# A change to a kernel

A Trainium2 kernel in Tile for eight cores. Each change is traced through the code before it is run; then its result is given, and at the end why.

## The inputs

From the reference program:

~~~python
kernel_name = 'mk_seq_preln_d1_jaxref_r8_932339'
~~~

The reference program's inputs, by name, type and shape, before any split over the cores:

~~~text
L0_attn_x: bfloat16 [2, 1024, 128]
L0_attn_W_spin: bfloat16 [128, 128]
L0_attn_b_spin: bfloat16 [128]
L0_attn_W_global: bfloat16 [128, 128]
L0_attn_W_J: bfloat16 [128, 128]
L0_attn_beta: bfloat16 [1]
L0_ffn_gate_w: bfloat16 [8, 128]
L0_ffn_w1: bfloat16 [8, 128, 256]
L0_ffn_w2: bfloat16 [8, 256, 128]
L0_ffn_w3: bfloat16 [8, 128, 256]
~~~

## The kernel

This version passes the check below.

~~~python
import math
import concourse.bass as bass
from concourse import mybir
from concourse.libnrt import PhysicalAddress, get_dma_mask_from_physical, logical_to_physical_core_id
ACT = mybir.ActivationFunctionType
ALU = mybir.AluOpType
AX = mybir.AxisListType
ET = mybir.EngineType
BF = mybir.dt.bfloat16
F32 = mybir.dt.float32
I32 = mybir.dt.int32
GROUPS = [list(range(8))]
NK, D, NQ, E, H = 1024, 128, 256, 8, 256
EPS = 1e-5
LIM = 50.0
ORDER = """
bn0 bn1 ag0 bn3 ag1 bn2 ve0 ag3 w2624:0 Tw ag2 bn5 pw0 Bmm ve1 WT bn7 Bs bn6 pw1 ag7 w384:4 Hmm nmr0 Amb ag6 n1_ n0_
Tg ve3 bn4 Hs pw3 nmr1 ag5 betaf w128:0 F0 ag4 n3_ n2_ ve2 xT0 TT pw2 nmr3 w576:1 F1 n7_ Amm n6_ GWm SG1 xT1 AT n4_ V0
GW n5_ F3 ST00 sq sk0 F2 xT3 ST10 xT2 EX00 NR MF nm V1 EX10 ST01 mf fl ST11 sk1 EX01 SG2 PV00 sg w256:3 PV01 EX11 IF
rec0 PV10 fd0 PV11 th0 rec1 rs0 fd1 b20 th1 a20 LOAD v20 rs1 p20 b21 a21 n20 v21 w3648:0 T20 p21 x2T0 w704:0 U100 n21
L0 U300 si00 mx0 T21 U101 df0 x2T1 U102 tg0 mk0 hs00 L1 U113 dn0 rc0 U110 mx1 si01 wg0 m300 df1 U112 e10 mk1 G00 tg1
e20 si02 G01 dn1 e30 U103 gm00 si12 U111 rc1 wn0 U301 wg1 gm01 si03 D00 G10 hs01 y00 G11 gm10 U302 si10 m301 U303 gs11
m302 U311 U310 si11 gm11 D02 hs11 m303 D01 U312 hs10 y01 U313 m311 m312 D03 si13 hs13 o0 D12 m310 D11 m313 D10 e11 D13
e21 e31 o1
""".split()
BANK = dict(
    item.split("=")
    for item in """
Bp=1 Tp=0 Hp=2 Gp=4 tp0=5 tp1=6 tp2=4 tp3=2 Ap=3 ST00=5 ST01=1 ST10=6 ST11=4 nrm=3 V0=1 V1=2 gw=7 mfp=7 sgp=0 zp0=5
xp0=7 lp0=2 gb00=2 gb01=1 h100=6 h300=1 yq0=2 h101=4 h301=5 Y=4 h102=5 h302=1 h103=4 h303=5 zp1=3 xp1=0 lp1=3 gb10=0
gb11=4 h110=6 h310=0 h111=3 h311=6 h112=0 h312=1 h113=7 h313=3
""".split()
)
ON = dict(
    item.split("=")
    for item in """
gm11=ACT m300=POOL m301=POOL m310=ACT m311=POOL m313=ACT mf=DVE n0=ACT n3=ACT n6=ACT raw00=1 sg=ACT sk1=DVE xT0=DVE
xT1=DVE xT2=DVE xT3=DVE
""".split()
)
FREE_BANKS = "0123"
def input_shard_spec():
    return {"L0_attn_x": ("core_a", None, None)}
def kernel(tc, ins, outs):
    nc = tc.nc
    PE, DVE, SC, PL, SP = nc.tensor, nc.vector, nc.scalar, nc.gpsimd, nc.sync
    ENG = {"DVE": DVE, "ACT": SC, "POOL": PL}
    x = ins["L0_attn_x"][0]
    out = outs[0]
    with (
        tc.tile_pool(name="sb", bufs=1) as cp,
        tc.tile_pool(name="ps", bufs=1, space=bass.MemoryType.PSUM) as pp,
    ):
        def sb(name, shape, dt=F32):
            return cp.tile(shape, dt, name=name)
        xr = x.rearrange("(c p t) d -> c p t d", c=4, p=128)
        xo = x.rearrange("(c t p) d -> c p t d", c=4, p=128)
        xb = sb("xb", [128, 8, D], BF)
        for arm in tc.SwitchCoreId([ET.SP], n=128):
            own = arm.logical % 4
            for c in range(4):
                SP.dma_start(out=xb[:, 2 * c : 2 * c + 2, :], in_=(xr if c else xo)[(own + c) % 4])
        W = sb("W", [128, D], BF)
        Wg = sb("Wg", [128, D], BF)
        WJ = sb("WJ", [128, D], BF)
        bcol = sb("bcol", [128, 1], BF)
        beta = sb("beta", [128, 1], BF)
        gw = sb("gw", [8, D], BF)
        w1 = sb("w1", [128, E, H], BF)
        w3 = sb("w3", [128, E, H], BF)
        w2 = sb("w2", [128, E, 2, D], BF)
        SP.dma_start(out=bcol[:], in_=ins["L0_attn_b_spin"].rearrange("(p o) -> p o", o=1))
        SP.dma_start(out=Wg[:], in_=ins["L0_attn_W_global"][:, :])
        SP.dma_start(out=gw[:], in_=ins["L0_ffn_gate_w"][:, :])
        SP.dma_start(out=beta[:], in_=ins["L0_attn_beta"].rearrange("(o p) -> o p", o=1).to_broadcast([128, 1]))
        SP.dma_start(out=w1[:], in_=ins["L0_ffn_w1"].rearrange("e d h -> d e h"))
        SP.dma_start(out=w3[:], in_=ins["L0_ffn_w3"].rearrange("e d h -> d e h"))
        SP.dma_start(out=w2[:], in_=ins["L0_ffn_w2"].rearrange("e (p c) d -> p e c d", c=2))
        ones = sb("ones", [128, 512], BF)
        ident = sb("ident", [128, 128], BF)
        nident = sb("nident", [128, 128], BF)
        ident2 = sb("ident2", [128, 128], BF)
        scratch = sb("scratch", [128, 1])
        epst = sb("epst", [128, 1])
        nhalf = sb("nhalf", [128, 2])
        ybuf = nc.dram_tensor("ybuf", [8, 2, 128, D], BF)
        osb = sb("osb", [128, 2, D], BF)
        st, mv, ve, rstd, nmr = sb("st", [128, 8, 6]), sb("mv", [128, 8, 2]), sb("ve", [128, 8]), sb("rstd", [128, 8]), sb("nmr", [128, 8])
        xn = sb("xn", [128, 8, D], BF)
        xnT = sb("xnT", [128, NK], BF)
        sk = sb("sk", [128, 8, D + 1], BF)
        AT = sb("AT", [128, NQ], BF)
        sq = sb("sq", [128, NQ], BF)
        nmax = sb("nmax", [128, 1])
        flag = sb("flag", [128, 1], I32)
        Bs, Hs, WT = sb("Bs", [128, D], BF), sb("Hs", [128, D], BF), sb("WT", [128, D], BF)
        TT = sb("TT", [128, D + 8], BF)
        WgT, gwT = TT[:, 0:D], TT[:, D : D + 8]
        GW = sb("GW", [128, D], BF)
        betaf = sb("betaf", [128, 1])
        mx, mxb = sb("mx", [128, 2, 2]), sb("mxb", [128, 2], BF)
        PT = sb("PT", [128, 2, 8, 128], BF)
        mf = sb("mf", [128, 1], BF)
        sg = sb("sg", [128, 2, D])
        h, th, fld = sb("h", [128, 2, D]), sb("th", [128, 2, D]), sb("fld", [128, 2, D])
        rden = sb("rden", [128, 2])
        st2, mv2, ve2, rs2 = sb("st2", [128, 2, 6]), sb("mv2", [128, 2, 2]), sb("ve2", [128, 2]), sb("rs2", [128, 2])
        x2 = sb("x2", [128, 2, D], BF)
        x2T = sb("x2T", [128, 2, 128], BF)
        sl = sb("sl", [128, 2, 4, 4, 128], BF)
        hh = sb("hh", [128, 2, 4, 4, 128], BF)
        h3s = sb("h3s", [128, 2, 4, 4, 128], BF)
        top, df, tg, dn, ee, mk = (sb(n, [128, 2, 8]) for n in ("top", "df", "tg", "dn", "ee", "mk"))
        es = sb("es", [128, 2])
        wgt = sb("wgt", [128, 2, 8], BF)
        wgn = sb("wgn", [128, 2, 8])
        xg = sb("xg", [128, 2, E, 128], BF)
        gs = sb("gs", [128, 2, E, 128], BF)
        acc = sb("acc", [128, 2, D])
        live = {}
        def ps(name, shape=(128, 512), dt=F32):
            if name not in live:
                live[name] = pp.tile(list(shape), dt, tag=f"bank{BANK[name]}", name=name)
            return live[name]
        def evac(name, dst, src, scale=1.0):
            if ON.get(name, "ACT") == "ACT":
                SC.activation(out=dst, in_=src, func=ACT.Copy, scale=scale)
            elif scale == 1.0:
                DVE.tensor_copy(out=dst, in_=src)
            else:
                DVE.tensor_scalar(out=dst, in0=src, scalar1=scale, scalar2=None, op0=ALU.mult)
        stages = {}
        def stage(name):
            def put(fn):
                stages[name] = fn
                return fn
            return put
        def filler(cols, bank):
            wt = pp.tile([128, 512], F32, tag=f"bank{bank}", name="warm")
            while cols > 0:
                PE.matmul(wt[:, 0 : min(512, cols)], lhsT=ones[:, 0:128], rhs=ones[:, 0 : min(512, cols)], start=True, stop=True)
                cols -= 512
        def q4(ap):
            return ap.rearrange("p (f q) -> p f q", f=4)
        @stage("Bmm")
        def _():
            PE.matmul(ps("Bp")[:, 0:D], lhsT=WJ[:], rhs=W[:], start=True, stop=True)
        @stage("Bs")
        def _():
            evac("Bs", Bs[:], ps("Bp")[:, 0:D])
        @stage("Tw")
        def _():
            PE.transpose(ps("Tp", [128, D], BF)[:], W[:], ident[:])
        @stage("WT")
        def _():
            evac("WT", WT[:], ps("Tp")[:])
        @stage("Hmm")
        def _():
            PE.matmul(ps("Hp", [128, D])[:], lhsT=W[:], rhs=Bs[:], start=True, stop=True)
        @stage("Hs")
        def _():
            evac("Hs", Hs[:], ps("Hp")[:])
        @stage("Tg")
        def _():
            gp = ps("Gp", [128, D + 8], BF)
            PE.transpose(gp[:, 0:D], Wg[:], ident[:])
            PE.transpose(gp[:, D : D + 8], gw[:], ident[0:8, 0:8])
        @stage("TT")
        def _():
            evac("TT", TT[:], ps("Gp")[:])
        @stage("GWm")
        def _():
            PE.matmul(ps("gw", [128, D])[:], lhsT=W[:], rhs=WgT, start=True, stop=True)
        @stage("GW")
        def _():
            evac("GW", GW[:], ps("gw")[:])
        @stage("betaf")
        def _():
            SC.activation(out=betaf[:], in_=beta[:], func=ACT.Copy)
        def ln1(t):
            @stage(f"bn{t}")
            def _():
                DVE.bn_stats(out=st[:, t, :], in_=xb[:, t, :])
            @stage(f"ag{t}")
            def _():
                DVE.bn_aggr(out=mv[:, t, :], in_=st[:, t, :])
            @stage(f"n{t}_")
            def _():
                on = ON.get(f"n{t}", "DVE")
                if on == "ACT":
                    SC.activation(
                        out=xn[:, t, :], in_=xb[:, t, :], func=ACT.Identity, scale=rstd[:, t : t + 1],
                        bias=nmr[:, t : t + 1],
                    )
                else:
                    ENG[on].tensor_scalar(
                        out=xn[:, t, :], in0=xb[:, t, :], scalar1=mv[:, t, 0:1], scalar2=rstd[:, t : t + 1],
                        op0=ALU.subtract, op1=ALU.mult,
                    )
        def ln1_pair(c):
            s2 = slice(2 * c, 2 * c + 2)
            @stage(f"ve{c}")
            def _():
                DVE.tensor_scalar(out=ve[:, s2], in0=mv[:, s2, 1], scalar1=EPS, scalar2=None, op0=ALU.add)
            @stage(f"pw{c}")
            def _():
                PL.tensor_tensor(out=rstd[:, s2], in0=ve[:, s2], in1=nhalf[:], op=ALU.pow)
            @stage(f"nmr{c}")
            def _():
                DVE.scalar_tensor_tensor(
                    out=nmr[:, s2], in0=mv[:, s2, 0], scalar=-1.0, in1=rstd[:, s2], op0=ALU.mult, op1=ALU.mult
                )
            @stage(f"F{c}")
            def _():
                tp = ps(f"tp{c}", [128, 2 * D], BF)
                for i in range(2):
                    PE.transpose(tp[:, i * D : (i + 1) * D], xn[:, 2 * c + i, :], ident[:])
            @stage(f"xT{c}")
            def _():
                evac(f"xT{c}", xnT[:, c * 256 : (c + 1) * 256], ps(f"tp{c}")[:])
        for t in range(8):
            ln1(t)
        for c in range(4):
            ln1_pair(c)
        @stage("Amb")
        def _():
            PE.matmul(ps("Ap", [128, NQ])[:], lhsT=Bs[:], rhs=bcol[:].to_broadcast([128, NQ]), start=True, stop=False)
        @stage("Amm")
        def _():
            PE.matmul(ps("Ap")[:], lhsT=Hs[:], rhs=xnT[:, 0:NQ], start=False, stop=True)
        @stage("AT")
        def _():
            evac("AT", AT[:], ps("Ap")[:], scale=1.0 / math.sqrt(D))
        @stage("sq")
        def _():
            ENG[ON.get("sq", "DVE")].tensor_tensor(out=sq[:], in0=AT[:], in1=AT[:], op=ALU.mult)
        @stage("NR")
        def _():
            PE.matmul(ps("nrm", [128, NQ])[:], lhsT=ones[:, 0:128], rhs=sq[:], start=True, stop=True)
        @stage("nm")
        def _():
            DVE.tensor_reduce(out=nmax[:], in_=ps("nrm")[:], axis=AX.X, op=ALU.max)
        @stage("fl")
        def _():
            DVE.tensor_scalar(out=flag[:], in0=nmax[:], scalar1=LIM * LIM / D, scalar2=None, op0=ALU.is_gt)
        def scoresT(bank, t, b, stop):
            for i in range(4):
                kt = 4 * b + i
                PE.matmul(
                    bank[:, i * 128 : (i + 1) * 128], lhsT=xnT[:, kt * 128 : (kt + 1) * 128],
                    rhs=AT[:, t * 128 : (t + 1) * 128], start=(i == 0), stop=(stop and i == 3), skip_group_check=True,
                )
        def expo(bank, t, b):
            SC.activation(out=PT[:, t, 4 * b : 4 * b + 4, :], in_=q4(bank[:]), func=ACT.Exp)
        def pv(zp, t, b):
            for kt in range(4 * b, 4 * b + 4):
                PE.matmul(zp[:], lhsT=PT[:, t, kt, :], rhs=sk[:, kt, :], start=(kt == 0), stop=(kt == 7))
        def attention(t):
            for b in range(2):
                stages[f"ST{t}{b}"] = lambda t=t, b=b: scoresT(ps(f"ST{t}{b}"), t, b, True)
                stages[f"EX{t}{b}"] = lambda t=t, b=b: expo(ps(f"ST{t}{b}"), t, b)
                stages[f"PV{t}{b}"] = lambda t=t, b=b: pv(ps(f"zp{t}", [128, D + 1]), t, b)
            @stage(f"rec{t}")
            def _():
                DVE.reciprocal(out=rden[:, t : t + 1], in_=ps(f"zp{t}")[:, D : D + 1])
            @stage(f"fd{t}")
            def _():
                DVE.scalar_tensor_tensor(
                    out=fld[:, t, :], in0=ps(f"zp{t}")[:, 0:D], scalar=rden[:, t : t + 1], in1=sg[:, t, :],
                    op0=ALU.mult, op1=ALU.add,
                )
            @stage(f"th{t}")
            def _():
                SC.activation(out=th[:, t, :], in_=fld[:, t, :], func=ACT.Tanh, scale=betaf[:])
            @stage(f"rs{t}")
            def _():
                DVE.tensor_tensor(out=h[:, t, :], in0=th[:, t, :], in1=xb[:, t, :], op=ALU.add)
            @stage(f"b2{t}")
            def _():
                DVE.bn_stats(out=st2[:, t, :], in_=h[:, t, :])
            @stage(f"a2{t}")
            def _():
                DVE.bn_aggr(out=mv2[:, t, :], in_=st2[:, t, :])
            @stage(f"v2{t}")
            def _():
                DVE.tensor_scalar(out=ve2[:, t : t + 1], in0=mv2[:, t, 1:2], scalar1=EPS, scalar2=None, op0=ALU.add)
            @stage(f"p2{t}")
            def _():
                PL.tensor_tensor(out=rs2[:, t : t + 1], in0=ve2[:, t : t + 1], in1=nhalf[:, 0:1], op=ALU.pow)
            @stage(f"n2{t}")
            def _():
                DVE.tensor_scalar(
                    out=x2[:, t, :], in0=h[:, t, :], scalar1=mv2[:, t, 0:1], scalar2=rs2[:, t : t + 1],
                    op0=ALU.subtract, op1=ALU.mult,
                )
            @stage(f"T2{t}")
            def _():
                PE.transpose(ps(f"xp{t}", [128, 128], BF)[:], x2[:, t, :], ident[:])
            @stage(f"x2T{t}")
            def _():
                if ON.get(f"x2T{t}", "DVE") == "DVE":
                    DVE.tensor_copy(out=x2T[:, t, :], in_=ps(f"xp{t}")[:])
                else:
                    SC.activation(out=x2T[:, t, :], in_=ps(f"xp{t}")[:], func=ACT.Copy)
        for t in range(2):
            attention(t)
        def values(g):
            @stage(f"V{g}")
            def _():
                vp = ps(f"V{g}", [128, 4, D])
                for i in range(4):
                    kt = 4 * g + i
                    PE.matmul(vp[:, i, :], lhsT=xnT[:, kt * 128 : (kt + 1) * 128], rhs=WT[:], start=True, stop=True)
            stages[f"sk{g}"] = lambda: evac(f"sk{g}", sk[:, 4 * g : 4 * g + 4, 0:D], ps(f"V{g}")[:])
        for g in range(2):
            values(g)
        @stage("MF")
        def _():
            mp = ps("mfp", [128, 1])
            for kt in range(8):
                PE.matmul(mp[:], lhsT=xn[:, kt, :], rhs=ones[:, 0:1], start=(kt == 0), stop=(kt == 7))
        @stage("mf")
        def _():
            evac("mf", mf[:], ps("mfp")[:], scale=1.0 / NK)
        @stage("SG1")
        def _():
            sp = ps("sgp", [128, 2, D])
            for t in range(2):
                PE.matmul(
                    sp[:, t, :], lhsT=xnT[:, t * 128 : (t + 1) * 128], rhs=WT[:], start=(t == 0), stop=False,
                    skip_group_check=True,
                )
                for rhs in (WgT, ident2[:]):
                    PE.matmul(
                        sp[:, t, :], lhsT=bcol[:].to_broadcast([128, 128]), rhs=rhs, start=False, stop=False,
                        skip_group_check=True,
                    )
        @stage("SG2")
        def _():
            sp = ps("sgp")
            for t in range(2):
                PE.matmul(
                    sp[:, t, :], lhsT=mf[:].to_broadcast([128, 128]), rhs=GW[:], start=False, stop=True,
                    skip_group_check=True,
                )
        @stage("sg")
        def _():
            if ON.get("sg", "DVE") == "DVE":
                DVE.tensor_copy(out=sg[:], in_=ps("sgp")[:])
            else:
                SC.activation(out=sg[:], in_=ps("sgp")[:], func=ACT.Copy)
        @stage("LOAD")
        def _():
            SC.activation(out=scratch[:], in_=epst[:], func=ACT.Silu)
        def safe_softmax():
            for t in range(2):
                banks = [pp.tile([128, 512], F32, tag=f"bank{FREE_BANKS[i]}", name="Ss") for i in range(2)]
                for hf in range(2):
                    PE.matmul(
                        banks[hf][:], lhsT=AT[:, t * 128 : (t + 1) * 128], rhs=xnT[:, hf * 512 : (hf + 1) * 512],
                        start=True, stop=True,
                    )
                    DVE.tensor_reduce(out=mx[:, t, hf : hf + 1], in_=banks[hf][:], axis=AX.X, op=ALU.max)
                DVE.tensor_tensor(out=mxb[:, t : t + 1], in0=mx[:, t, 0:1], in1=mx[:, t, 1:2], op=ALU.max)
                for b in range(2):
                    bank = pp.tile([128, 512], F32, tag=f"bank{FREE_BANKS[b]}", name="STs")
                    scoresT(bank, t, b, False)
                    PE.matmul(
                        q4(bank[:]), lhsT=mxb[:, t : t + 1].to_broadcast([128, 128]),
                        rhs=nident[:].unsqueeze(1).to_broadcast([128, 4, 128]), start=False, stop=True,
                        skip_group_check=True,
                    )
                    expo(bank, t, b)
            for b in range(2):
                pv(ps("zp0"), 0, b)
        def router(t):
            @stage(f"L{t}")
            def _():
                PE.matmul(ps(f"lp{t}", [128, 8])[:], lhsT=x2T[:, t, :], rhs=gwT, start=True, stop=True)
            @stage(f"mx{t}")
            def _():
                DVE.max(out=top[:, t, :], in_=ps(f"lp{t}")[:])
            @stage(f"df{t}")
            def _():
                DVE.tensor_scalar(
                    out=df[:, t, :], in0=ps(f"lp{t}")[:], scalar1=top[:, t, 0:1], scalar2=None, op0=ALU.subtract
                )
            @stage(f"mk{t}")
            def _():
                DVE.tensor_scalar(
                    out=mk[:, t, :], in0=ps(f"lp{t}")[:], scalar1=top[:, t, 1:2], scalar2=2.0, op0=ALU.is_ge, op1=ALU.mult
                )
            @stage(f"tg{t}")
            def _():
                SC.activation(out=tg[:, t, :], in_=df[:, t, :], func=ACT.Tanh, scale=0.5)
            @stage(f"dn{t}")
            def _():
                DVE.tensor_scalar(
                    out=dn[:, t, :], in0=tg[:, t, :], scalar1=-1.0, scalar2=1.0, op0=ALU.mult, op1=ALU.add
                )
            @stage(f"rc{t}")
            def _():
                DVE.reciprocal(out=dn[:, t, :], in_=dn[:, t, :])
            @stage(f"wg{t}")
            def _():
                DVE.scalar_tensor_tensor(
                    out=wgt[:, t, :], in0=dn[:, t, :], scalar=0.5, in1=mk[:, t, :], op0=ALU.subtract, op1=ALU.mult
                )
            @stage(f"e1{t}")
            def _():
                DVE.tensor_scalar(
                    out=ee[:, t, :], in0=dn[:, t, :], scalar1=2.0, scalar2=-1.0, op0=ALU.mult, op1=ALU.add
                )
            @stage(f"e2{t}")
            def _():
                DVE.tensor_reduce(out=es[:, t : t + 1], in_=ee[:, t, :], axis=AX.X, op=ALU.add)
            @stage(f"e3{t}")
            def _():
                DVE.reciprocal(out=es[:, t : t + 1], in_=es[:, t : t + 1])
            @stage(f"wn{t}")
            def _():
                DVE.tensor_scalar(out=wgn[:, t, :], in0=wgt[:, t, :], scalar1=es[:, t : t + 1], scalar2=None, op0=ALU.mult)
        raw = [[p for p in range(4) if ON.get(f"raw{t}{p}") == "1"] for t in range(2)]
        first = {}
        def gates(t, g):
            es4 = [e for p in (2 * g, 2 * g + 1) if p not in raw[t] for e in (2 * p, 2 * p + 1)]
            if not es4:
                return
            n = len(es4)
            sl4 = slice(es4[0], es4[0] + n)
            on = ON.get(f"gm{t}{g}", "DVE")
            @stage(f"G{t}{g}")
            def _():
                gb = ps(f"gb{t}{g}", [128, 4, 128])
                for i, e in enumerate(es4):
                    PE.matmul(
                        gb[:, i, :], lhsT=wgt[:, t, e : e + 1].to_broadcast([128, 128]), rhs=ident[:], start=True, stop=True
                    )
            @stage(f"gs{t}{g}")
            def _():
                SC.activation(out=gs[:, t, sl4, :], in_=ps(f"gb{t}{g}")[:, 0:n, :], func=ACT.Copy)
            @stage(f"gm{t}{g}")
            def _():
                (PL if on == "POOL" else DVE).tensor_tensor(
                    out=xg[:, t, sl4, :], in0=ps(f"gb{t}{g}")[:, 0:n, :] if on == "DVE" else gs[:, t, sl4, :],
                    in1=x2T[:, t, :].unsqueeze(1).to_broadcast([128, n, 128]), op=ALU.mult,
                )
        def mm_up(hp, w, t, p, rhs):
            for i in range(2):
                for c in range(2):
                    PE.matmul(hp[:, 2 * i + c, :], lhsT=w[:, 2 * p + i, c::2], rhs=rhs(2 * p + i), start=True, stop=True)
        def pair(t, p):
            on = ON.get(f"m3{t}{p}", "DVE")
            @stage(f"U1{t}{p}")
            def _():
                mm_up(ps(f"h1{t}{p}", [128, 4, 128]), w1, t, p, lambda e: x2T[:, t, :])
            @stage(f"si{t}{p}")
            def _():
                SC.activation(out=sl[:, t, p], in_=ps(f"h1{t}{p}")[:], func=ACT.Silu)
            @stage(f"U3{t}{p}")
            def _():
                mm_up(
                    ps(f"h3{t}{p}", [128, 4, 128]), w3, t, p,
                    (lambda e: x2T[:, t, :]) if p in raw[t] else (lambda e: xg[:, t, e, :]),
                )
            @stage(f"hs{t}{p}")
            def _():
                SC.activation(out=h3s[:, t, p], in_=ps(f"h3{t}{p}")[:], func=ACT.Copy)
            @stage(f"m3{t}{p}")
            def _():
                (PL if on == "POOL" else DVE).tensor_tensor(
                    out=hh[:, t, p], in0=ps(f"h3{t}{p}")[:] if on == "DVE" else h3s[:, t, p], in1=sl[:, t, p], op=ALU.mult
                )
            @stage(f"D{t}{p}")
            def _():
                for i in range(2):
                    for c in range(2):
                        e = 2 * p + i
                        if p in raw[t]:
                            y = ps(f"yq{t}", [128, 4, D])[:, 2 * raw[t].index(p) + i, :]
                            key, start = f"yq{t}", f"yq{t}" not in first
                        else:
                            y = ps("Y", [128, 2, D])[:, t, :]
                            key, start = "Y", "Y" not in first
                        first[key] = True
                        PE.matmul(
                            y, lhsT=hh[:, t, p, 2 * i + c, :], rhs=w2[:, e, c, :], start=start, stop=(c == 1),
                            skip_group_check=True,
                        )
        def gated_sum(t):
            todo = [e for p in raw[t] for e in (2 * p, 2 * p + 1)]
            for i, e in enumerate(todo):
                @stage(f"y{t}{e}")
                def _(i=i, e=e):
                    DVE.scalar_tensor_tensor(
                        out=acc[:, t, :], in0=ps(f"yq{t}")[:, i, :], scalar=wgn[:, t, e : e + 1],
                        in1=acc[:, t, :] if i else h[:, t, :], op0=ALU.mult, op1=ALU.add,
                    )
            @stage(f"o{t}")
            def _():
                DVE.scalar_tensor_tensor(
                    out=osb[:, t, :], in0=ps("Y")[:, t, :], scalar=es[:, t : t + 1],
                    in1=acc[:, t, :] if todo else h[:, t, :], op0=ALU.mult, op1=ALU.add,
                )
        for t in range(2):
            router(t)
            for g in range(2):
                gates(t, g)
            for p in range(4):
                pair(t, p)
            gated_sum(t)
        with tc.manual_schedule(engines={ET.PE, ET.DVE, ET.Activation, ET.Pool}):
            PL.dma_start(out=W[:], in_=ins["L0_attn_W_spin"][:, :])
            PL.dma_start(out=WJ[:], in_=ins["L0_attn_W_J"][:, :])
            DVE.memset(ones[:], 1.0)
            DVE.memset(epst[:], 0.0)
            PL.affine_select(
                out=ident[:], in_=ones[:, 0:128], pattern=[[-1, 128]], compare_op=ALU.is_equal,
                fill=0.0, base=0, channel_multiplier=1,
            )
            SC.activation(out=scratch[:], in_=epst[:], func=ACT.Exp)
            DVE.memset(nhalf[:], -0.5)
            DVE.memset(sk[:, :, D : D + 1], 1.0)
            DVE.tensor_scalar(out=nident[:], in0=ident[:], scalar1=-1.0, scalar2=None, op0=ALU.mult)
            DVE.tensor_scalar(out=ident2[:], in0=ident[:], scalar1=2.0, scalar2=None, op0=ALU.mult)
            for name in ORDER:
                if name == "IF":
                    unsafe = nc.values_load(
                        flag[0:1, 0:1], engines=[ET.PE, ET.DVE, ET.Activation], min_val=0, max_val=1,
                        skip_runtime_bounds_check_because="a comparison gives 0 or 1",
                    )
                    with tc.If(unsafe > 0):
                        safe_softmax()
                elif name[0] == "w" and ":" in name:
                    cols, bank = name[1:].split(":")
                    filler(int(cols), bank)
                else:
                    stages[name]()
        with tc.collective(replica_groups=GROUPS, shared_outs=[ybuf[:, :, :, :]], sems=2) as cc:
            for arm in tc.SwitchCoreId([ET.Pool], n=128):
                rank = arm.logical % 8
                if rank == 0:
                    total = 0
                    for r in range(1, 8):
                        src = logical_to_physical_core_id(arm.logical + r, arm.node_id_4)
                        total += bin(get_dma_mask_from_physical(src, arm.pa.phys)).count("1")
                    cc.wait_entry_barrier(synchronizes=[ybuf[:, :, :, :]])
                    for t in range(2):
                        cc.wait_inc(cc.sems[t], total, acquire=[ybuf[:, t, :, :]])
                else:
                    dst = logical_to_physical_core_id(arm.logical - rank, arm.node_id_4)
                    pa = PhysicalAddress.from_phys(dst, node_id=arm.node_id_4)
                    for t in range(2):
                        cc.remote_dma(
                            ybuf[rank, t, :, :], osb[:, t, :], remote_sem=cc.sems[t], pid=pa.pnc,
                            routing_id=pa.rid, dma_engine_mask=get_dma_mask_from_physical(arm.pa.phys, dst),
                        )
        orow = out.rearrange("b n d -> (b n) d").rearrange("(r t p) d -> r t p d", r=8, p=128)
        for arm in tc.SwitchCoreId([ET.SP], n=128):
            if arm.logical % 8 == 0:
                SP.dma_start(out=orow[0].rearrange("t p d -> p t d"), in_=osb[:])
                for t in range(2):
                    SP.dma_start(out=orow[1:8, t], in_=ybuf[1:8, t, :, :])
~~~

## The check

Each version is built for the chip and then run in the instruction-level simulator with its race detector on. The run must end, and the outputs must be finite and agree with the reference within bounds. A version can fail by a data race, a semaphore race, a deadlock, NaN or inf, wrong values, a read of memory that it has not written, or a refusal by the build. The simulator fills memory that was never written with NaN and refuses most reads of bytes that still belong to an earlier tile. Tile gives a tile its slot at its first write; tiles of one tag take their slots in the order in which the code first writes them, while other ready work may be reordered; a deadlock over slots is found when the kernel is built. The race detector takes semaphore waits and drains, with what follows from them, as order. Queue order serves between TensorE's matmuls and transposes, except in the row-tile case below; on another engine it does not order a compute instruction's write after an earlier compute instruction's read, whatever the distance. It also counts as data races, when nothing orders them, two engines on one PSUM bank and 32-partition quadrant, reads included; two matmuls from different row tiles of one tiling mode into one bank and quadrant; and two Pool instructions in which different Q7 cores both read or both write the same 16 partitions, the cores being counted from each operand's start partition. A wait on an engine's compute instruction covers its earlier compute instructions. Most reads of SBUF or PSUM bytes last written under another tensor's name are refused, padding included.

## Change 1, to the kernel above

~~~diff
--- before.py
+++ after.py
@@ -15,8 +15,8 @@
 LIM = 50.0
 ORDER = """
 bn0 bn1 ag0 bn3 ag1 bn2 ve0 ag3 w2624:0 Tw ag2 bn5 pw0 Bmm ve1 WT bn7 Bs bn6 pw1 ag7 w384:4 Hmm nmr0 Amb ag6 n1_ n0_
-Tg ve3 bn4 Hs pw3 nmr1 ag5 betaf w128:0 F0 ag4 n3_ n2_ ve2 xT0 TT pw2 nmr3 w576:1 F1 n7_ Amm n6_ GWm SG1 xT1 AT n4_ V0
-GW n5_ F3 ST00 sq sk0 F2 xT3 ST10 xT2 EX00 NR MF nm V1 EX10 ST01 mf fl ST11 sk1 EX01 SG2 PV00 sg w256:3 PV01 EX11 IF
+Tg ve3 bn4 Hs pw3 nmr1 ag5 betaf w128:0 F0 ag4 n3_ n2_ ve2 xT0 TT pw2 nmr3 w576:1 F1 n7_ Amm n6_ GWm xT1 AT n4_ V0 GW
+n5_ F3 ST00 sq sk0 F2 xT3 ST10 xT2 EX00 NR MF nm V1 EX10 ST01 mf fl ST11 sk1 EX01 SG1 SG2 PV00 sg w256:3 PV01 EX11 IF
 rec0 PV10 fd0 PV11 th0 rec1 rs0 fd1 b20 th1 a20 LOAD v20 rs1 p20 b21 a21 n20 v21 w3648:0 T20 p21 x2T0 w704:0 U100 n21
 L0 U300 si00 mx0 T21 U101 df0 x2T1 U102 tg0 mk0 hs00 L1 U113 dn0 rc0 U110 mx1 si01 wg0 m300 df1 U112 e10 mk1 G00 tg1
 e20 si02 G01 dn1 e30 U103 gm00 si12 U111 rc1 wn0 U301 wg1 gm01 si03 D00 G10 hs01 y00 G11 gm10 U302 si10 m301 U303 gs11
@@ -59,7 +59,7 @@
         for arm in tc.SwitchCoreId([ET.SP], n=128):
             own = arm.logical % 4
             for c in range(4):
-                SP.dma_start(out=xb[:, 2 * c : 2 * c + 2, :], in_=(xr if c else xo)[(own + c) % 4])
+                SP.dma_start(out=xb[:, 2 * c : 2 * c + 2, :], in_=xr[(own + c) % 4])
         W = sb("W", [128, D], BF)
         Wg = sb("Wg", [128, D], BF)
         WJ = sb("WJ", [128, D], BF)
@@ -73,6 +73,9 @@
         SP.dma_start(out=Wg[:], in_=ins["L0_attn_W_global"][:, :])
         SP.dma_start(out=gw[:], in_=ins["L0_ffn_gate_w"][:, :])
         SP.dma_start(out=beta[:], in_=ins["L0_attn_beta"].rearrange("(o p) -> o p", o=1).to_broadcast([128, 1]))
+        xq = sb("xq", [128, 2, D], BF)
+        for arm in tc.SwitchCoreId([ET.SP], n=128):
+            SP.dma_start(out=xq[:], in_=xo[arm.logical % 4])
         SP.dma_start(out=w1[:], in_=ins["L0_ffn_w1"].rearrange("e d h -> d e h"))
         SP.dma_start(out=w3[:], in_=ins["L0_ffn_w3"].rearrange("e d h -> d e h"))
         SP.dma_start(out=w2[:], in_=ins["L0_ffn_w2"].rearrange("e (p c) d -> p e c d", c=2))
@@ -81,6 +84,7 @@
         nident = sb("nident", [128, 128], BF)
         ident2 = sb("ident2", [128, 128], BF)
         scratch = sb("scratch", [128, 1])
+        opened = sb("opened", [128, 1])
         epst = sb("epst", [128, 1])
         nhalf = sb("nhalf", [128, 2])
         ybuf = nc.dram_tensor("ybuf", [8, 2, 128, D], BF)
@@ -88,6 +92,8 @@
         st, mv, ve, rstd, nmr = sb("st", [128, 8, 6]), sb("mv", [128, 8, 2]), sb("ve", [128, 8]), sb("rstd", [128, 8]), sb("nmr", [128, 8])
         xn = sb("xn", [128, 8, D], BF)
         xnT = sb("xnT", [128, NK], BF)
+        xnq = xnT[:, 0:NQ].rearrange("d (t p) -> d p t", t=2)
+        xqT = sb("xqT", [128, 2, 128], BF)
         sk = sb("sk", [128, 8, D + 1], BF)
         AT = sb("AT", [128, NQ], BF)
         sq = sb("sq", [128, NQ], BF)
@@ -227,7 +233,7 @@
             PE.matmul(ps("Ap", [128, NQ])[:], lhsT=Bs[:], rhs=bcol[:].to_broadcast([128, NQ]), start=True, stop=False)
         @stage("Amm")
         def _():
-            PE.matmul(ps("Ap")[:], lhsT=Hs[:], rhs=xnT[:, 0:NQ], start=False, stop=True)
+            PE.matmul(ps("Ap")[:], lhsT=Hs[:], rhs=xnq, start=False, stop=True)
         @stage("AT")
         def _():
             evac("AT", AT[:], ps("Ap")[:], scale=1.0 / math.sqrt(D))
@@ -274,7 +280,7 @@
                 SC.activation(out=th[:, t, :], in_=fld[:, t, :], func=ACT.Tanh, scale=betaf[:])
             @stage(f"rs{t}")
             def _():
-                DVE.tensor_tensor(out=h[:, t, :], in0=th[:, t, :], in1=xb[:, t, :], op=ALU.add)
+                DVE.tensor_tensor(out=h[:, t, :], in0=th[:, t, :], in1=xq[:, t, :], op=ALU.add)
             @stage(f"b2{t}")
             def _():
                 DVE.bn_stats(out=st2[:, t, :], in_=h[:, t, :])
@@ -324,10 +330,11 @@
             evac("mf", mf[:], ps("mfp")[:], scale=1.0 / NK)
         @stage("SG1")
         def _():
+            PL.tensor_copy(out=xqT[:].rearrange("d t p -> d (t p)").rearrange("d (p t) -> d p t", t=2), in_=xnq)
             sp = ps("sgp", [128, 2, D])
             for t in range(2):
                 PE.matmul(
-                    sp[:, t, :], lhsT=xnT[:, t * 128 : (t + 1) * 128], rhs=WT[:], start=(t == 0), stop=False,
+                    sp[:, t, :], lhsT=xqT[:, t, :], rhs=WT[:], start=(t == 0), stop=False,
                     skip_group_check=True,
                 )
                 for rhs in (WgT, ident2[:]):
@@ -521,6 +528,7 @@
             SC.activation(out=scratch[:], in_=epst[:], func=ACT.Exp)
             DVE.memset(nhalf[:], -0.5)
             DVE.memset(sk[:, :, D : D + 1], 1.0)
+            DVE.memset(opened[:], 0.0)
             DVE.tensor_scalar(out=nident[:], in0=ident[:], scalar1=-1.0, scalar2=None, op0=ALU.mult)
             DVE.tensor_scalar(out=ident2[:], in0=ident[:], scalar1=2.0, scalar2=None, op0=ALU.mult)
             for name in ORDER:
@@ -536,7 +544,7 @@
                     filler(int(cols), bank)
                 else:
                     stages[name]()
-        with tc.collective(replica_groups=GROUPS, shared_outs=[ybuf[:, :, :, :]], sems=2) as cc:
+        with tc.collective(replica_groups=GROUPS, shared_outs=[ybuf[:, :, :, :], opened[:]], sems=2) as cc:
             for arm in tc.SwitchCoreId([ET.Pool], n=128):
                 rank = arm.logical % 8
                 if rank == 0:
~~~

### Trace

1. Hunks in order.
- ORDER: `SG1` moves from after `GWm` to just before `SG2`; it touches PSUM tag bank0 (`sgp=0`).
- The `xb` load: chunk 0 now comes through `xr` instead of `xo`.
- New `xq` [128,2,128] BF, loaded on SP from `xo[arm.logical % 4]`.
- New `opened` [128,1] F32.
- New view `xnq` of `xnT[:, 0:256]`; new tile `xqT` [128,2,128] BF.
- `Amm`: the moving operand becomes `xnq`.
- `rs{t}`: the residual comes from `xq`.
- `SG1`: a Pool `tensor_copy` writes `xqT`, and the lhsT becomes `xqT[:, t, :]`.
- A DVE memset of `opened`.
- `shared_outs` gains `opened[:]`.

2. Row order of `xb`. Under "(c p t) d", tile t, partition p of the own chunk holds row 2p+t of its 256. Before, it held row t*128+p. At p=0: t=0 gives row 0 and t=1 gives row 1. At p=64: rows 128 and 129. At p=127: rows 254 and 255. After `F0`/`xT0`, `xnT` column t*128+p holds row 2p+t. Every reader that takes own rows as queries must undo this: these are `Amm`, `SG1` and `rs{t}`.

3. `Amm`. `xnq` is "d (t p) -> d p t" with t=2, so free element (p,t) is column t*128+p, which is row 2p+t. Walked with t innermost, the flat index 2p+t meets row 2p+t: index 0 is column 0, index 1 is column 128 (row 1), index 255 is column 255 (row 255). So `Ap[:, j]` is query row j. `Amb` adds the same column everywhere, so the order does not affect it. `AT[:, t*128:(t+1)*128]` then holds rows t*128+p, as the output layout wants.

4. Is that operand legal? The moving operand is [128][128,2] with steps 1 and 128 elements along the partition; dim 0 remains the partition, as the SBUF page of the Trainium skill requires. It has 256 columns, within the 512 limit. The out is 2-D `ps("Ap")[:]` of 256 columns while rhs is 3-D. The element counts agree. Elsewhere `q4(bank[:])` pairs a 3-D out with a 3-D rhs, which neither shows nor excludes a check on equal shapes. The Trainium skill does not say. A small risk of refusal remains open here.

5. The Pool copy. Out: `xqT` flattened to 256, then "d (p t) -> d p t" puts element (p,t) at flat 2p+t. In: (p,t) is column t*128+p, row 2p+t. So flat row r receives row r, and `xqT[:, t, :]` is rows t*128 to t*128+127. Both shapes are [128,128,2]. Both operands are in SBUF, so the rule against Pool in PSUM is not touched. Both start at partition 0, so Q7 core k reads and writes only partitions 16k to 16k+15.

6. Who orders the copy? `xT0` on DVE writes `xnT[:, 0:256]`, and stands well before `SG1` in ORDER; Tile tracks that read after write, and the PE read of `xqT` after Pool. Pool's neighbours are `pw2` before and `p20` after. `p20` depends through `b20`, `rs0`, `th0`, `fd0` on `sg`, which depends on `SG1`; Pool issues the copy first, so there is no cycle. All writes of `xqT` come from one instruction, under its own name.

7. Does moving `SG1` disturb bank0? Bank0 writers in code order: `w2624:0`, `Tp`, `w128:0`, then `sgp`, then (inside IF) `Ss` at FREE_BANKS index 0, then `w704:0`, `xp1`, and later ones. Between `w128:0` and the new `SG1` the fillers are `w576:1` only; `V1` is bank 2, `ST01` bank 1, `ST11` bank 4. The order of first writes within the tag is unchanged. `Tp` was read out by `WT` earlier. `sg` reads `sgp` before IF, so the safe path's `Ss` follows it.

8. Accumulation in `sgp`. t=0 has `start=True`, which clears the whole bank's bits; t=1's first matmul has start False and overwrites its cleared columns. `SG2` follows directly and adds. By the PSUM page of the Trainium skill that is the sound form for two groups in disjoint columns of one bank. `SG2` needs `mf` and `GW`, both earlier in ORDER. `WgT`, `bcol` and `ident2` remain unwritten after their set-up.

9. Can a DVE or ACT access meet PE in bank0? The last one before is `WT`'s read of `Tp`; the next is `sg`, which depends on `SG2`. There is no overlap.

10. Keys and values. `PT[:, t, kt, :]` has keys from `xnT` tile kt; `sk[:, kt, :]` is made from the same `xnT` columns. Both permute alike, so the softmax sum is unaffected. `MF` sums over all tokens and does not care about order. The `safe_softmax` maximum runs over all keys of each `AT` query.

11. Residual. `fld` and `th` have partition p equal to row t*128+p: `zp` from `AT` order, `sg` from `xqT` order. `xq` loads `xo[own]`, row t*128+p, the same. `h = th + xq` lines up, and `orow` "(r t p) d" expects exactly it. Was `xb` own data used elsewhere as the residual? Only `rs{t}` used it, and that line is changed.

12. The `xq` load: `own` is `arm.logical % 4`, the same formula as for `xb`. Each arm writes the whole tile, whose shape matches [128,2,128]. It is issued on SP before w1, and `rs0` waits for it through Tile. It depends on nothing computed.

13. `opened`. The memset on DVE writes all 128x1 before the collective names it. The dependencies are one way: the collective's opening may wait for this memset, and the memset waits for nothing of the collective. So no cycle and no unwritten bytes. `wait_entry_barrier(synchronizes=[ybuf...])` does not name `opened`; is each shared output required there? The printed lines do not show the builder's rule, and no peer writes or reads `opened`. `total`, the `sems` and the waits per t are unchanged: each rank still sends one DMA per t, so no new increment can meet a wait.

14. Weighing. The three consumers of own rows are all repaired consistently, and bank0 keeps its sequence. Two points rest on builder checks not shown: the 2-D out against the 3-D rhs in `Amm`, and an SBUF tile in `shared_outs`. The riskiest new access is the Pool read of `xnq` into `xqT`; it is closed by the matching rearranges in the `PL.tensor_copy` line and the tracked `xT0` write. The forecast is a pass, with a build refusal the likeliest alternative.

Verdict before the run: it passes the check (chance of passing: 72 in 100).

### Result

The version passed the check.

## Why change 1 passed

A near version read memory that it had not written, or went out of bounds:

~~~text
concourse.bass_interp.WorkerFailure: Worker process crashed during simulation: 1 (exit code 1), 2 (exit code 1), 3 (exit code 1), 4 (exit code 1), 5 (exit code 1), 6 (exit code 1), 7 (exit code 1), 8 (exit code 1)
Worker 1 raised RuntimeError: Attempt to read data for sbuf tensor xqT_776 (id: 33) accessed memory that's uninitialized
(The other workers' errors are in this exception's `raised`, and on stderr.)
~~~

From that version to this one:

~~~diff
--- before.py
+++ after.py
@@ -16,6 +16,6 @@
 ORDER = """
 bn0 bn1 ag0 bn3 ag1 bn2 ve0 ag3 w2624:0 Tw ag2 bn5 pw0 Bmm ve1 WT bn7 Bs bn6 pw1 ag7 w384:4 Hmm nmr0 Amb ag6 n1_ n0_
-Tg ve3 bn4 Hs pw3 nmr1 ag5 betaf w128:0 F0 ag4 n3_ n2_ ve2 xT0 TT pw2 nmr3 w576:1 F1 n7_ Amm n6_ GWm SG1 xT1 AT n4_ V0
-GW n5_ F3 ST00 sq sk0 F2 xT3 ST10 xT2 EX00 NR MF nm V1 EX10 ST01 mf fl ST11 sk1 EX01 SG2 PV00 sg w256:3 PV01 EX11 IF
+Tg ve3 bn4 Hs pw3 nmr1 ag5 betaf w128:0 F0 ag4 n3_ n2_ ve2 xT0 TT pw2 nmr3 w576:1 F1 n7_ Amm n6_ GWm xT1 AT n4_ V0 GW
+n5_ F3 ST00 sq sk0 F2 xT3 ST10 xT2 EX00 NR MF nm V1 EX10 ST01 mf fl ST11 sk1 EX01 SG1 SG2 PV00 sg w256:3 PV01 EX11 IF
 rec0 PV10 fd0 PV11 th0 rec1 rs0 fd1 b20 th1 a20 LOAD v20 rs1 p20 b21 a21 n20 v21 w3648:0 T20 p21 x2T0 w704:0 U100 n21
 L0 U300 si00 mx0 T21 U101 df0 x2T1 U102 tg0 mk0 hs00 L1 U113 dn0 rc0 U110 mx1 si01 wg0 m300 df1 U112 e10 mk1 G00 tg1
@@ -238,5 +238,4 @@
         def _():
             evac("AT", AT[:], ps("Ap")[:], scale=1.0 / math.sqrt(D))
-            PL.tensor_copy(out=xqT[:], in_=xnT[:, 0:NQ].rearrange("d (p t) -> d t p", t=2))
         @stage("sq")
         def _():
@@ -332,4 +331,5 @@
         @stage("SG1")
         def _():
+            PL.tensor_copy(out=xqT[:].rearrange("d t p -> d (t p)").rearrange("d (p t) -> d p t", t=2), in_=xnq)
             sp = ps("sgp", [128, 2, D])
             for t in range(2):
~~~

The easiest place to break was the first write of `xqT`. Tile follows the order in which the code writes things: a read written ahead of its producer has no producer to wait for.

In the near version the copy stood in stage `AT`, while ORDER had `GWm SG1 xT1 AT`. The `SG1` matmul with `lhsT=xqT[:, t, :]` therefore came first. Its message names `xqT_776` as "uninitialized", which fits that pair.

This version puts `PL.tensor_copy(out=xqT..., in_=xnq)` at the head of `SG1`, just before the matmuls; that alone supplies the write. The shift of `SG1` to before `SG2` is not needed for it, since `xT0` already precedes both positions, and in bank0 no other first write is passed.

The near copy also chose other columns. `rearrange("d (p t) -> d t p", t=2)` takes column 2p+t for element (t,p), but row t*128+p sits at column (p%2)*128 + 64t + p//2. For t=0, p=1 it takes column 2 (row 4) where row 1 is at column 128. Wrong values would be likely there; not run. In this version the `xnq` view and the interleaved output put row r at flat r.

That such a read is refused comes from the message and the check's text.

On a chip. No chip run of this version is shown, and a pass in the simulator leaves that open.

The trace in hindsight. Steps 5 and 6 decided it: the copy's index map, and "All writes of `xqT` come from one instruction", written ahead of the PE read. Two steps are false in a detail. Step 7 lists "then (inside IF) `Ss` at FREE_BANKS index 0, then `w704:0`": `STs` also takes bank0 inside IF, and `w3648:0` comes before `w704:0`. Both follow `SG1`, so the conclusion stands. Step 13 says "each rank still sends one DMA per t": rank 0 sends none and only receives, but the counts are unchanged all the same. The pass settles the doubts of steps 4 and 14: the build accepts the 2-D out with the 3-D `xnq` rhs, and an SBUF tile in `shared_outs`. Those two rested on builder rules not printed.

To carry over. When an operand is rerouted through a new tile filled inside one named stage, check in the ORDER list that the filling stage precedes every reading stage, then run the rearrange by hand for an odd index.
